# A change to a kernel

A Trainium2 kernel in raw Bass. Each change is traced through the code before it is run; then its result is given, and at the end why.

## The inputs

From the reference program:

~~~python
kernel_name = 'mk_early_fusion_d1_tok_img1024_r4_230333'
~~~

The reference program's inputs, by name, type and shape:

~~~text
x: float32 [64, 3, 96, 96]
txt: float32 [64, 32, 256]
L0_tok_W_lin: float32 [256, 768]
L0_tok_b_lin: float32 [256]
L0_tok_class_token: float32 [1, 1, 256]
L0_tok_position_embeddings: float32 [1, 37, 256]
L0_attn_W_dq: float32 [256, 64]
L0_attn_W_uq: float32 [64, 256]
L0_attn_q_ln_g: float32 [64]
L0_attn_q_ln_b: float32 [64]
L0_attn_W_dkv: float32 [256, 64]
L0_attn_W_ukv: float32 [64, 512]
L0_attn_kv_ln_g: float32 [64]
L0_attn_kv_ln_b: float32 [64]
L0_attn_W_o: float32 [256, 256]
L0_ffn_w12: float32 [8, 1024, 256]
L0_ffn_w3: float32 [8, 256, 512]
L0_ffn_gate_w: float32 [8, 256]
~~~

## The kernel

This version passes the check below. Parts that the changes do not touch are left out, as marked.

~~~python
import concourse.bass as bass
from concourse import mybir
from contextlib import ExitStack
P = 128
BATCH, IMG, TXT = 64, 36, 32
S = 1 + IMG + TXT
TOKENS = BATCH * S
D = 256
F = 768
FK = F // P
DK = D // P
IMG_TOKENS = BATCH * IMG
IMG_TILES = IMG_TOKENS // P
HEADS, DH = 16, 16
GROUPS = 4
UNITS = HEADS // GROUPS
PROJ = D // 4
E = 8
# ... lines 19 to 21 left out
TILES = (TOKENS * TOP - E) // P + E
# ... lines 23 to 27 left out
MASKED = -1e30
def build(nc, patches, txt, w_lin, base_rows, pos, w_down, gamma, beta, w_uq, w_ukv, w_o, w12, w3, gate, out):
# ... lines 30 to 33 left out
    AX = mybir.AxisListType
# ... lines 35 to 37 left out
    with ctx:
# ... lines 39 to 46 left out
        W12 = sb(ctx, "W12", [P, E * DK * 2 * HID])
        W3 = sb(ctx, "W3", [P, E * HK * D])
        rows = sb(ctx, "rows", [S, BATCH, REC])
        scores_all = sb(ctx, "scores_all", [S, BATCH, E])
        ident = sb(ctx, "ident", [P, P])
        weights_in = sem("weights_in")
        consts_ready = sem("consts_ready")
        embed_and_block(nc, ctx, sb, ps, sem, locals())
        route_and_experts(nc, ctx, sb, ps, sem, locals())
def after(eng, semaphore, value):
    if not (isinstance(value, int) and value <= 0):
        eng.wait_ge(semaphore, value)
# ... lines 59 to 67 left out
def embed(nc, sb, ps, sem, env):
    ALU, ACT = env["ALU"], env["ACT"]
    patches, out, emb_rows, slot_rows = env["patches"], env["out"], env["emb_rows"], env["slot_rows"]
    W12, W3, ident, weights_in, consts_ready = (env[n] for n in ("W12", "W3", "ident", "weights_in", "consts_ready"))
    base_sb, pos_sb, w_down_sb, gamma_sb, beta_sb = (env[n] for n in ("base_sb", "pos_sb", "w_down_sb", "gamma_sb", "beta_sb"))
    w_qk, w_v, w_o_sb, gate_sb, minus_half, zero_rows = (env[n] for n in ("w_qk", "w_v", "w_o_sb", "gate_sb", "minus_half", "zero_rows"))
    h_in, v_sb, small_in, pads_cleared = (env[n] for n in ("h_in", "v_sb", "small_in", "pads_cleared"))
    with ExitStack() as ctx:
# ... lines 76 to 87 left out
        def _(sp):
            sp.dma_start(w_lin_sb[:, :, :], env["w_lin"].rearrange("(k p) d -> p k d", p=P)).then_inc(w_lin_in, 16)
            for t in range(IMG_TILES):
# ... lines 91 to 95 left out
                if t == 0:
                    sp.dma_start(base_sb[:, :], env["base_rows"]).then_inc(small_in, 16)
                    sp.dma_start(pos_sb[:, :], env["pos"]).then_inc(small_in, 16)
                    sp.dma_start(w_down_sb[:, :, :],
# ... lines 100 to 103 left out
                    spread = w_qk[:, :, :].rearrange("p u (g d) -> p (u g) d", g=GROUPS)
                    sp.dma_start(spread[0:PROJ, :, 0:DH],
                                 env["w_uq"].rearrange("p (h d) -> p h d", d=DH)).then_inc(small_in, 16)
                    sp.dma_start(spread[PROJ:P, :, 0:DH],
                                 env["w_ukv"][:, 0:D].rearrange("p (h d) -> p h d", d=DH)).then_inc(small_in, 16)
# ... lines 109 to 116 left out
        def _(pool):
            pool.memset(w_qk[:, :, :], 0.0).then_inc(zeros_made, 1)
            pool.memset(zero_rows[:, :], 0.0).then_inc(zeros_made, 1)
            pool.memset(minus_half[:, :], -0.5).then_inc(consts_ready, 1)
            for n in range(2):
                pool.memset(v_sb[n][:, :, :], 1.0).then_inc(consts_ready, 1)
            pool.memset(ident[:, :], 0.0).then_inc(consts_ready, 1)
            pool.wait_ge(consts_ready, 4)
            pool.affine_select(out=ident[:, :], in_=ident[:, :], compare_op=ALU.not_equal, fill=1.0, base=0,
                               pattern=[[-1, P]], channel_multiplier=1).then_inc(consts_ready, 1)
            pool.wait_ge(zeros_made, 2)
            for t in range(0, TILES, 4):
                pool.dma_start(slot_rows[t * P:(t + 4) * P, :].rearrange("(n p) c -> p n c", p=P),
                               zero_rows[:, :].unsqueeze(1).to_broadcast([P, 4, REC])).then_inc(pads_cleared, 16)
            pool.dma_start(out[TOKENS:OUT_ROWS, :], zero_rows[:, 0:D]).then_inc(pads_cleared, 16)
        @block.scalar
        def _(act):
            for e in range(E):
                act.dma_start(W12[:, e * DK * 2 * HID:(e + 1) * DK * 2 * HID].rearrange("p (k h) -> p k h", k=DK),
# ... lines 136 to 138 left out
            for t in range(IMG_TILES):
# ... lines 140 to 142 left out
                act.activation(emb_sb[t % 2][:, :], ps_emb[t % 2], ACT.Copy).then_inc(emb_copied, 1)
# ... lines 144 to 146 left out
        def _(pe):
            pe.wait_ge(consts_ready, 5)
            pe.wait_ge(w_lin_in, 16)
            for t in range(IMG_TILES):
# ... lines 151 to 153 left out
                for k in range(FK):
                    mm = pe.matmul(ps_emb[t % 2], patch_sb[t % 2][:, k, :], w_lin_sb[:, k, :],
                                   start=(k == 0), stop=(k == FK - 1))
                mm.then_inc(emb_mm, 1)
def embed_and_block(nc, outer, sb, ps, sem, env):
    fp32, ALU, ACT, AX = env["fp32"], env["ALU"], env["ACT"], env["AX"]
    patches, txt, out = env["patches"], env["txt"], env["out"]
    emb_rows, slot_rows = env["emb_rows"], env["slot_rows"]
    W12, W3, rows, scores_all, ident = (env[n] for n in ("W12", "W3", "rows", "scores_all", "ident"))
    weights_in, consts_ready = env["weights_in"], env["consts_ready"]
    ctx = ExitStack()
    with ctx:
        base_sb = sb(ctx, "base_sb", [1 + IMG, D])
        pos_sb = sb(ctx, "pos_sb", [1 + IMG, D])
        w_down_sb = sb(ctx, "w_down_sb", [P, DK, P])
        gamma_sb = sb(ctx, "gamma_sb", [P, 1])
        beta_sb = sb(ctx, "beta_sb", [P, 1])
        w_qk = sb(ctx, "w_qk", [P, UNITS, P])
        w_v = sb(ctx, "w_v", [P, D])
        w_o_sb = sb(ctx, "w_o_sb", [P, DK, D])
        gate_sb = sb(ctx, "gate_sb", [P, DK, E])
        minus_half = sb(ctx, "minus_half", [S, 2])
        zero_rows = sb(ctx, "zero_rows", [P, REC])
        small_in = sem("small_in")
        pads_cleared = sem("pads_cleared")
        h_in = [sb(ctx, f"h_in{n}", [S, D]) for n in range(2)]
        v_sb = [sb(ctx, f"v_sb{n}", [S, HEADS, DH + 1]) for n in range(2)]
        embed(nc, sb, ps, sem, {**env, **locals()})
        stats1 = sb(ctx, "stats1", [S, 6])
        mv1 = sb(ctx, "mv1", [S, 2])
        rstd1 = sb(ctx, "rstd1", [S, 1])
        xn = sb(ctx, "xn", [S, D])
        xn_t = sb(ctx, "xn_t", [P, DK, S])
        stats_c = sb(ctx, "stats_c", [S, 2, 6])
        mv_c = sb(ctx, "mv_c", [S, 2, 2])
        rstd_c = sb(ctx, "rstd_c", [S, 2])
        cn = sb(ctx, "cn", [S, P])
        c_t = [sb(ctx, f"c_t{n}", [P, S]) for n in range(2)]
        q_t = sb(ctx, "q_t", [P, UNITS, S])
        k_t = sb(ctx, "k_t", [P, UNITS, S])
        probs = [sb(ctx, f"probs{n}", [S, HEADS, S]) for n in range(2)]
        zeros_out = sb(ctx, "zeros_out", [S, HEADS, S])
        row_max = sb(ctx, "row_max", [S, HEADS])
        p_t = [sb(ctx, f"p_t{n}", [S, UNITS * S]) for n in range(2)]
        inv_sum = sb(ctx, "inv_sum", [S, HEADS])
        o_norm = sb(ctx, "o_norm", [S, HEADS, DH])
        o_t = sb(ctx, "o_t", [P, DK, S])
        h_out = [sb(ctx, f"h_out{n}", [S, D]) for n in range(2)]
        stats2 = sb(ctx, "stats2", [S, 6])
        mv2 = sb(ctx, "mv2", [S, 2])
        rstd2 = sb(ctx, "rstd2", [S, 1])
        xn2 = sb(ctx, "xn2", [S, D])
        xn2_t = sb(ctx, "xn2_t", [P, DK, S])
        ps_scores = ps(ctx, "ps_scores", [P, GROUPS, 512])
        ps_pt = [ps(ctx, f"ps_pt{n}", [P, 512]) for n in range(2)]
        ps_in = ps(ctx, "ps_in", [P, 512])
        ps_out = ps(ctx, "ps_out", [P, 512])
        ps_xt = ps_in[:, 0:DK * S].rearrange("p (k s) -> p k s", k=DK)
        ps_down = ps_in[0:S, 144:144 + P]
        ps_ct = ps_in[:, 280:280 + S]
# ... lines 214 to 221 stand in the diff
        h_kept = sem("h_kept")
        stats1_done, mv1_done, rstd1_done = sem("stats1_done"), sem("mv1_done"), sem("rstd1_done")
        xn_ready = sem("xn_ready")
        xt_done, xt_copied = sem("xt_done"), sem("xt_copied")
        down_done = sem("down_done")
        stats_c_done, mv_c_done, rstd_c_done = sem("stats_c_done"), sem("mv_c_done"), sem("rstd_c_done")
        cn_ready = sem("cn_ready")
        ct_done, ct_copied = sem("ct_done"), sem("ct_copied")
        qk_done, qk_copied = sem("qk_done"), sem("qk_copied")
        v_done, v_copied = sem("v_done"), sem("v_copied")
        scores_done, scores_copied = sem("scores_done"), sem("scores_copied")
        causal_done = sem("causal_done")
        zero_marked, zero_masked, max_done, shifted, exp_done = (
            sem("zero_marked"), sem("zero_masked"), sem("max_done"), sem("shifted"), sem("exp_done"))
        pt_done, pt_copied, pv_unit = sem("pt_done"), sem("pt_copied"), sem("pv_unit")
        inv_done, o_ready = sem("inv_done"), sem("o_ready")
        ot_done, ot_copied, wo_done = sem("ot_done"), sem("ot_copied"), sem("wo_done")
        h_out_ready = sem("h_out_ready")
        h_stored = [sem(f"h_stored{n}") for n in range(2)]
        stats2_done, mv2_done, rstd2_done = sem("stats2_done"), sem("mv2_done"), sem("rstd2_done")
        aggr1, aggr2, aggr_c = sem("aggr1"), sem("aggr2"), sem("aggr_c")
# ... lines 243 to 249 stand in the diff
        def _(sp):
            def load(b, par):
                after(sp, xn_ready, b - 1)
                after(sp, h_kept, b - 1)
                if isinstance(b, int):
                    img, text = emb_rows[b * IMG:(b + 1) * IMG, :], txt[b * TXT:(b + 1) * TXT, :]
                else:
                    img, text = emb_rows[bass.ds(b * IMG, IMG), :], txt[bass.ds(b * TXT, TXT), :]
                sp.dma_start(h_in[par][0:1, :], zero_rows[0:1, 0:D]).then_inc(loaded[par], 16)
                sp.dma_start(h_in[par][1:1 + IMG, :], img).then_inc(loaded[par], 16)
                sp.dma_start(h_in[par][1 + IMG:S, :], text).then_inc(loaded[par], 16)
            def store(b, par):
                sp.wait_ge(h_out_ready, b + 1)
                dst = out[b * S:(b + 1) * S, :] if isinstance(b, int) else out[bass.ds(b * S, S), :]
                sp.dma_start(dst, h_out[par][:, :]).then_inc(h_stored[par], 16)
            def body(s, par, active):
                if active(0):
                    load(s, par)
                if active(4):
                    store(s - 4, par)
            peeled = run_steps(sp, body, HEAD, END, BATCH)
            for s in range(END, ALL):
                peeled(s, BATCH)
            for n in range(2):
                sp.wait_ge(h_stored[n], 16 * (BATCH // 2))
            sp.wait_ge(pads_cleared, 16 * (TILES // 4 + 1))
        @block.gpsimd
        def _(pool):
            masked = pool.to_reg(MASKED)
            def body(s, par, active):
                if active(0):
                    pool.wait_ge(mv1_done, s + 1)
                    after(pool, xn_ready, s)
# ... lines 283 to 288 stand in the diff
                    pool.tensor_tensor(rstd2[:, :], mv2[:, 1:2], minus_half[:, 0:1], ALU.pow).then_inc(rstd2_done, 1)
                if active(0):
                    pool.wait_ge(mv_c_done, s + 1)
                    after(pool, cn_ready, s)
                    pool.tensor_tensor(rstd_c[:, :], mv_c[:, :, 1], minus_half[:, :], ALU.pow).then_inc(rstd_c_done, 1)
# ... lines 294 to 305 stand in the diff
            for s in range(END, ALL):
                peeled(s, BATCH)
# ... lines 308 to 321 stand in the diff
                                   ACT.Copy).then_inc(qk_copied, 1)
                if active(2):
                    act.wait_ge(v_done, s - 1)
# ... lines 325 to 358 stand in the diff
                        mm = pe.transpose(ps_ot[:, k, :],
                                          o_norm[:, k * (P // DH):(k + 1) * (P // DH), :].rearrange("p h d -> p (h d)"),
                                          ident[0:S, 0:S])
                    mm.then_inc(ot_done, 1)
                if active(0):
                    pe.wait_ge(xn_ready, s + 1)
                    after(pe, ct_copied, s)
# ... lines 366 to 376 stand in the diff
                    ct = c_t[1 - par]
                    for u in range(UNITS):
                        pe.matmul(ps_scores[:, 0, u * S:(u + 1) * S], w_qk[0:PROJ, u, :], ct[0:PROJ, :],
                                  start=True, stop=True)
# ... lines 381 to 445 stand in the diff
        @block.vector
        def _(dve):
            dve.wait_ge(small_in, 16 * SMALL)
            dve.tensor_tensor(base_sb[:, :], base_sb[:, :], pos_sb[:, :], ALU.add).then_inc(base_ready, 1)
            dve.wait_ge(base_ready, 1)
            def body(s, par, active):
# ... lines 452 to 481 stand in the diff
                                      ALU.mult).then_inc(xn_ready, 1)
                if active(4):
                    b = s - 4
                    dve.wait_ge(wo_done, b + 1)
                    after(dve, h_stored[par], 16 * (b // 2) if isinstance(b, int) else (b - par) * 8)
                    hs = (rows[:, b, 0:D] if isinstance(b, int)
                          else rows[:, bass.ds(b, 1), 0:D].rearrange("p a d -> p (a d)"))
                    dve.tensor_tensor(h_out[par][:, :], ps_wo, hs, ALU.add).then_inc(h_out_ready, 1)
                    dve.wait_ge(h_out_ready, b + 1)
# ... lines 491 to 498 stand in the diff
                    dve.tensor_scalar(mv2[:, 1:2], mv2[:, 1:2], EPS, None, ALU.add).then_inc(mv2_done, 1)
                if active(0):
                    dve.wait_ge(down_done, s + 1)
                    for n in range(2):
                        stat = dve.bn_stats(stats_c[:, n, :], ps_down[:, n * PROJ:(n + 1) * PROJ])
# ... lines 504 to 525 stand in the diff
                    for n in range(2):
                        last = dve.tensor_scalar(cn[:, n * PROJ:(n + 1) * PROJ],
# ... lines 528 to 535 stand in the diff
                    dve.tensor_copy(dst, ps_gate).then_inc(gate_copied, 1)
            peeled = run_steps(dve, body, HEAD, END, BATCH)
            for s in range(END, ALL):
                peeled(s, BATCH)
def route_and_experts(nc, outer, sb, ps, sem, env):
    fp32, i32, ALU, ACT, AX = env["fp32"], env["i32"], env["ALU"], env["ACT"], env["AX"]
    out, slot_rows = env["out"], env["slot_rows"]
    W12, W3, rows, scores_all, ident = (env[n] for n in ("W12", "W3", "rows", "scores_all", "ident"))
    weights_in = env["weights_in"]
    ctx = ExitStack()
    with ctx:
        tie_rank = sb(ctx, "tie_rank", [S, E])
        before = sb(ctx, "before", [S, S])
        ones = sb(ctx, "ones", [S, S])
        iota_i = sb(ctx, "iota_i", [P, P], i32)
        token_i = sb(ctx, "token_i", [S, BATCH], i32)
        first = [sb(ctx, f"first{n}", [S, BATCH, E]) for n in range(TOP)]
        work = sb(ctx, "work", [S, BATCH, E])
        work2 = sb(ctx, "work2", [S, BATCH, E])
        rest = sb(ctx, "rest", [S, BATCH, E])
        top = [sb(ctx, f"top{n}", [S, BATCH]) for n in range(TOP)]
        small = sb(ctx, "small", [S, BATCH])
        both = sb(ctx, "both", [S, BATCH, E])
        running = sb(ctx, "running", [S, BATCH, E])
        count_i = sb(ctx, "count_i", [S, E], i32)
        tiles_f = sb(ctx, "tiles_f", [S, E])
        tile_end = sb(ctx, "tile_end", [S, E])
        tile_start = sb(ctx, "tile_start", [S, E])
        slot_f = sb(ctx, "slot_f", [S, TOP, BATCH])
        slot_i = sb(ctx, "slot_i", [S, TOP, BATCH], i32)
        tile_no = sb(ctx, "tile_no", [1, TILES])
        tile_expert = sb(ctx, "tile_expert", [1, TILES])
        tile_expert_i = sb(ctx, "tile_expert_i", [1, TILES], i32)
        trash_row = sb(ctx, "trash_row", [P, 1])
        my_slot = [sb(ctx, f"my_slot{n}", [P, 1]) for n in range(2)]
        x_in = [sb(ctx, f"x_in{n}", [P, REC]) for n in range(2)]
        x_t = [sb(ctx, f"x_t{n}", [P, DK, P]) for n in range(2)]
        gated = sb(ctx, "gated", [P, HID])
        hidden = [sb(ctx, f"hidden{n}", [P, HID]) for n in range(2)]
        hidden_t = [sb(ctx, f"hidden_t{n}", [P, HK, P]) for n in range(1)]
# ... lines 576 to 581 left out
        ps_xt = ps(ctx, "ps_xt_moe", [P, DK, P])
# ... lines 583 to 594 left out
        xt_done, xt_copied = sem("moe_xt_done"), sem("moe_xt_copied")
# ... lines 596 to 602 left out
        HEAD, END, ALL = 4, TILES, TILES + 2
        block = ctx.enter_context(nc.Block())
        @block.gpsimd
        def _(pool):
            pool.iota(token_i[:, :], pattern=[[S, BATCH]], base=1, channel_multiplier=1).then_inc(made, 1)
            pool.iota(iota_i[:, 0:E], pattern=[[-1, E]], base=E, channel_multiplier=0).then_inc(made, 1)
            pool.iota(iota_i[:, E:E + TILES], pattern=[[1, TILES]], base=0, channel_multiplier=0).then_inc(made, 1)
            pool.iota(iota_i[:, P - 1:P], pattern=[[0, 1]], base=0, channel_multiplier=1).then_inc(made, 1)
            pool.memset(ones[:, :], 1.0).then_inc(made, 1)
            pool.wait_ge(made, 5)
            pool.affine_select(out=before[:, :], in_=ones[:, :], compare_op=ALU.is_gt, fill=0.0, base=0,
                               pattern=[[1, S]], channel_multiplier=-1).then_inc(made, 1)
            pool.wait_ge(slots_ready, 1)
            for b in range(BATCH):
# ... lines 617 to 620 left out
            last_row = pool.to_reg(OUT_ROWS - 1)
            def body(s, par, active):
                if active(2):
                    t = s - 2
                    added = 16 * t if isinstance(t, int) else pool.to_reg(t * 16)
                    done = t + 1 if isinstance(t, int) else pool.to_reg(t + 1)
                    pool.wait_ge(slots_ready, 1)
                    after(pool, y_added, added)
                    pool.wait_ge(y_ready, done)
                    pool.wait_ge(dest_known, done)
                    pool.indirect_dma_start(
                        out=out[:, :], out_offset=bass.IndirectOffsetOnAxis(ap=dest[par][:, 0:1], axis=0),
                        in_=y_sb[par][:, :], in_offset=None, bounds_check=last_row,
                        compute_op=ALU.add).then_inc(y_added, 16)
            peeled = run_steps(pool, body, HEAD, END, TILES)
            for s in range(END, ALL):
# ... lines 637 to 639 left out
        def _(sp):
            sp.wait_ge(scattered, 16 * BATCH * TOP)
            def body(s, par, active):
                if active(0):
                    after(sp, xt_done, s - 1)
                    after(sp, dest_known, s - 1)
                    after(sp, weight_known, s - 1)
                    src = slot_rows[s * P:(s + 1) * P, :] if isinstance(s, int) else slot_rows[bass.ds(s * P, P), :]
                    sp.dma_start(x_in[par][:, :], src).then_inc(x_loaded[par], 16)
            peeled = run_steps(sp, body, HEAD, END, TILES)
        @block.vector
        def _(dve):
# ... lines 652 to 656 left out
            def per_expert(ap):
                return ap.unsqueeze(2).to_broadcast([S, BATCH, E])
            dve.wait_ge(made, 6)
            link(dve.tensor_copy(tie_rank[:, :], iota_i[0:S, 0:E]))
            link(dve.tensor_copy(tile_no[:, :], iota_i[0:1, E:E + TILES]))
            link(dve.tensor_scalar(trash_row[:, :], iota_i[:, P - 1:P], float(TOKENS + 1), None, ALU.add))
            for n in range(2):
                link(dve.tensor_scalar(my_slot[n][:, :], iota_i[:, P - 1:P], float(n * P), None, ALU.add))
            ranks = tie_rank[:, :].unsqueeze(1).to_broadcast([S, BATCH, E])
            scores = scores_all
            for n in range(TOP):
                link(dve.tensor_reduce(top[n][:, :], scores[:, :, :], AX.X, ALU.max))
                link(dve.tensor_tensor(work[:, :, :], scores[:, :, :], per_expert(top[n][:, :]), ALU.is_equal))
                link(dve.tensor_tensor(work[:, :, :], work[:, :, :], ranks, ALU.mult))
                link(dve.tensor_reduce(small[:, :], work[:, :, :], AX.X, ALU.max))
                link(dve.tensor_tensor(first[n][:, :, :], work[:, :, :], per_expert(small[:, :]), ALU.is_equal))
                if n == 0:
                    link(dve.scalar_tensor_tensor(rest[:, :, :], first[0][:, :, :], MASKED, scores_all[:, :, :],
                                                  ALU.mult, ALU.add))
                    scores = rest
            dve.tensor_tensor(both[:, :, :], first[0][:, :, :], first[1][:, :, :], ALU.add).then_inc(both_ready, 1)
            dve.tensor_tensor(small[:, :], top[1][:, :], top[0][:, :], ALU.subtract).then_inc(gap_ready, 1)
            dve.wait_ge(gap_exp, 1)
            link(dve.tensor_scalar(top[0][:, :], small[:, :], 1.0, None, ALU.add))
            link(dve.reciprocal(top[1][:, :], top[0][:, :]))
            link(dve.tensor_copy(rows[:, :, REC_P1], top[1][:, :]))
            link(dve.tensor_tensor(rows[:, :, REC_P2], top[1][:, :], small[:, :], ALU.mult))
            link(dve.tensor_copy(rows[:, :, REC_ID], token_i[:, :]))
            dve.wait_ge(prefix_done, 1)
            link(dve.tensor_copy(work[:, :, :], ps_total.rearrange("p (b e) -> p b e", e=E)))
            for e in range(E):
                link(dve.tensor_tensor_scan(running[:, :, e], work[:, :, e], work[:, :, e], 0.0, ALU.bypass, ALU.add)
                     if False else dve.tensor_tensor_scan(running[:, :, e], ones[:, 0:BATCH], work[:, :, e], 0.0,
                                                          ALU.mult, ALU.add))
            link(dve.tensor_scalar(count_i[:, :], running[:, BATCH - 1, :], float(P - 1), None, ALU.add))
            link(dve.tensor_scalar(count_i[:, :], count_i[:, :], P.bit_length() - 1, None, ALU.arith_shift_right))
            link(dve.tensor_copy(tiles_f[:, :], count_i[:, :]))
            link(dve.tensor_tensor_scan(tile_end[:, :], ones[:, 0:E], tiles_f[:, :], 0.0, ALU.mult, ALU.add))
            link(dve.tensor_tensor(tile_start[:, :], tile_end[:, :], tiles_f[:, :], ALU.subtract))
            link(dve.tensor_scalar(tiles_f[:, :], tile_start[:, :], float(P), None, ALU.mult))
            link(dve.tensor_tensor(work2[:, :, :], running[:, :, :], work[:, :, :], ALU.subtract))
            link(dve.tensor_tensor(work2[:, :, :], work2[:, :, :], ps_prefix.rearrange("p (b e) -> p b e", e=E), ALU.add))
            link(dve.tensor_tensor(work2[:, :, :], work2[:, :, :],
                                   tiles_f[:, :].unsqueeze(1).to_broadcast([S, BATCH, E]), ALU.add))
            for n in range(TOP):
                link(dve.tensor_tensor(work[:, :, :], work2[:, :, :], first[n][:, :, :], ALU.mult))
                link(dve.tensor_reduce(slot_f[:, n, :], work[:, :, :], AX.X, ALU.add))
            link(dve.tensor_copy(rows[:, :, REC_SLOT], slot_f[:, 0, :]))
            dve.tensor_copy(slot_i[:, :, :], slot_f[:, :, :]).then_inc(slots_ready, 1)
            link(dve.tensor_scalar(tile_expert[:, :], tile_no[:, :], tile_start[0:1, 1:2], None, ALU.is_ge))
            for e in range(2, E):
                link(dve.scalar_tensor_tensor(tile_expert[:, :], tile_no[:, :], tile_start[0:1, e:e + 1],
                                              tile_expert[:, :], ALU.is_ge, ALU.add))
            dve.tensor_copy(tile_expert_i[:, :], tile_expert[:, :]).then_inc(tile_expert_ready, 1)
            def body(s, par, active):
                if active(1):
                    t = s - 1
                    x, mine = x_in[1 - par], my_slot[1 - par]
                    dve.wait_ge(x_loaded[1 - par], 16 * (t // 2 + 1) if isinstance(t, int) else (t - (1 - par) + 2) * 8)
                    after(dve, slot_moved, t - 1)
                    after(dve, weight_known, t)
                    after(dve, dest_known, t)
                    dve.tensor_scalar(is_first[:, :], x[:, REC_SLOT:REC_SLOT + 1], mine[:, 0:1], None,
                                      ALU.is_equal).then_inc(first_known, 1)
                    dve.wait_ge(first_known, t + 1)
                    dve.tensor_scalar(second_p[:, :], is_first[:, :], 0.0, x[:, REC_P2:REC_P2 + 1], ALU.is_equal,
                                      ALU.mult).then_inc(second_known, 1)
                    dve.tensor_scalar(pad_row[:, :], x[:, REC_ID:REC_ID + 1], 0.0, trash_row[:, 0:1], ALU.is_equal,
                                      ALU.mult).then_inc(pad_known, 1)
                    dve.tensor_scalar(mine[:, :], mine[:, :], float(2 * P), None, ALU.add).then_inc(slot_moved, 1)
                    dve.wait_ge(second_known, t + 1)
                    dve.scalar_tensor_tensor(weight[1 - par][:, :], is_first[:, :], x[:, REC_P1:REC_P1 + 1],
                                             second_p[:, :], ALU.mult, ALU.add).then_inc(weight_known, 1)
                    dve.wait_ge(pad_known, t + 1)
                    after(dve, y_added, 16 * (t - 1) if isinstance(t, int) else (t - 1) * 16)
                    dve.scalar_tensor_tensor(dest[1 - par][:, :], pad_row[:, :], -1.0, x[:, REC_ID:REC_ID + 1],
                                             ALU.add, ALU.add).then_inc(dest_known, 1)
                if active(2):
# ... lines 735 to 737 left out
                    after(dve, y_added, 16 * (t - 1) if isinstance(t, int) else (t - 1) * 16)
                    dve.tensor_scalar(y_sb[par][:, :], ps_y[:, 0:D], weight[par][:, 0:1], None,
                                      ALU.mult).then_inc(y_ready, 1)
                if active(1):
                    t = s - 1
                    dve.wait_ge(silu_done, t + 1)
                    after(dve, ht_done, t - 1)
                    dve.tensor_tensor(hidden[1 - par][:, :], gated[:, :], ps_h[1 - par][:, 1, :],
                                      ALU.mult).then_inc(hidden_ready, 1)
            peeled = run_steps(dve, body, HEAD, END, TILES)
            for s in range(END, ALL):
                peeled(s, TILES)
        @block.scalar
        def _(act):
            act.wait_ge(gap_ready, 1)
            act.activation(small[:, :], small[:, :], ACT.Exp).then_inc(gap_exp, 1)
            def body(s, par, active):
                if active(0):
                    act.wait_ge(xt_done, s + 1)
                    after(act, h_done, s - 1)
                    act.activation(x_t[par][:, :, :], ps_xt[:, :, :], ACT.Copy).then_inc(xt_copied, 1)
                if active(2):
                    act.wait_ge(ht_done, s - 1)
                    act.activation(hidden_t[0][:, :, :], ps_ht[:, :, :], ACT.Copy).then_inc(ht_copied, 1)
                if active(1):
                    act.wait_ge(h_done, s)
                    after(act, hidden_ready, s - 1)
                    act.activation(gated[:, :], ps_h[1 - par][:, 0, :], ACT.Silu).then_inc(silu_done, 1)
            peeled = run_steps(act, body, HEAD, END, TILES)
            for s in range(END, ALL):
                peeled(s, TILES)
        @block.tensor
        def _(pe):
# ... lines 771 to 777 left out
            pe.wait_ge(weights_in, 16 * 2 * E)
            def body(s, par, active):
                if active(0):
                    pe.wait_ge(x_loaded[par], 16 * (s // 2 + 1) if isinstance(s, int) else (s - par + 2) * 8)
                    after(pe, xt_copied, s)
                    for k in range(DK):
                        mm = pe.transpose(ps_xt[:, k, :], x_in[par][:, k * P:(k + 1) * P], ident[:, :])
                    mm.then_inc(xt_done, 1)
                if active(2):
                    pe.wait_ge(hidden_ready, s - 1)
                    for c in range(HK):
                        mm = pe.transpose(ps_ht[:, c, :], hidden[par][:, c * P:(c + 1) * P], ident[:, :])
                    mm.then_inc(ht_done, 1)
                if active(1):
                    t = s - 1
                    e = expert_of(t)
                    pe.wait_ge(xt_copied, t + 1)
                    after(pe, hidden_ready, t - 1)
                    for half in range(2):
                        for k in range(DK):
                            mm = pe.matmul(ps_h[1 - par][:, half, :], x_t[1 - par][:, k, :],
                                           W12[:, bass.ds(e * (DK * 2 * HID) + (k * 2 + half) * HID, HID)],
                                           start=(k == 0), stop=(k == DK - 1))
                    mm.then_inc(h_done, 1)
                if active(2):
# ... lines 803 to 805 left out
                    after(pe, y_ready, t)
                    for c in range(HK):
                        mm = pe.matmul(ps_y[:, 0:D], hidden_t[0][:, c, :],
                                       W3[:, bass.ds(e * (HK * D) + c * D, D)],
                                       start=(c == 0), stop=(c == HK - 1))
                    mm.then_inc(y_done, 1)
            def expert_of(t):
                at = tile_expert_i[0:1, t:t + 1] if isinstance(t, int) else tile_expert_i[0:1, bass.ds(t, 1)]
                return pe.value_load(at, min_val=0, max_val=E - 1)
            peeled = run_steps(pe, body, HEAD, END, TILES)
            for s in range(END, ALL):
# ... lines 817 to 850 left out
~~~

## The check

Each version is built for the chip and then run in the instruction-level simulator with its race detector on. The run must end, and the outputs must be finite and agree with the reference within bounds. A version can fail by a data race, a semaphore race, a deadlock, NaN or inf, wrong values, a read of memory that it has not written, or a refusal by the build. The simulator fills memory that was never written with NaN and refuses most reads of bytes that still belong to an earlier tile. The race detector takes semaphore waits and drains, with what follows from them, as order. Queue order serves between TensorE's matmuls and transposes, except in the row-tile case below; on another engine it does not order a compute instruction's write after an earlier compute instruction's read, whatever the distance. It also counts as data races, when nothing orders them, two engines on one PSUM bank and 32-partition quadrant, reads included; two matmuls from different row tiles of one tiling mode into one bank and quadrant; and two Pool instructions in which different Q7 cores both read or both write the same 16 partitions, the cores being counted from each operand's start partition. A wait on an engine's compute instruction covers its earlier compute instructions. Most reads of SBUF or PSUM bytes last written under another tensor's name are refused, padding included.

## Change 1, to the kernel above

~~~diff
--- before.py
+++ after.py
@@ -214,8 +214,8 @@
         ps_o = ps_out[0:S, 0:HEADS * (DH + 1)].rearrange("p (h d) -> p h d", h=HEADS)
         ps_ot = ps_out[:, 0:DK * S].rearrange("p (k s) -> p k s", k=DK)
         ps_wo = ps_out[0:S, 144:144 + D]
-        ps_x2t = ps_out[:, 0:DK * S].rearrange("p (k s) -> p k s", k=DK)
-        ps_gate = ps_out[0:S, 144:144 + E]
+        ps_x2t = ps_scores[:, 3, 0:DK * S].rearrange("p (k s) -> p k s", k=DK)
+        ps_gate = ps_scores[0:S, 3, 144:144 + E]
         base_ready = sem("base_ready")
         loaded = [sem(f"loaded{n}") for n in range(2)]
         h_ready = sem("h_ready")
@@ -243,7 +243,7 @@
         xn2_ready, row_kept = sem("xn2_ready"), sem("row_kept")
         x2t_done, x2t_copied, gate_done, gate_copied = (
             sem("x2t_done"), sem("x2t_copied"), sem("gate_done"), sem("gate_copied"))
-        HEAD, END, ALL = 6, BATCH, BATCH + 4
+        HEAD, END, ALL = 8, BATCH, BATCH + 5
         SMALL = 10
         block = ctx.enter_context(nc.Block())
         @block.sync
@@ -283,6 +283,13 @@
                     pool.tensor_tensor(rstd1[:, :], mv1[:, 1:2], minus_half[:, 0:1], ALU.pow).then_inc(rstd1_done, 1)
                     pool.wait_ge(h_ready, s + 1)
                     pool.tensor_copy(batch_rows(s), h_in[par][:, :].unsqueeze(1)).then_inc(h_kept, 1)
+                if active(2):
+                    copied = s - 1 if isinstance(s, int) else pool.to_reg(s - 1)
+                    pool.wait_ge(consts_ready, 5)
+                    pool.wait_ge(scores_copied, copied)
+                    pr = probs[par]
+                    pool.affine_select(out=pr[:, :, :], in_=pr[:, :, :], compare_op=ALU.is_ge, fill=masked, base=0,
+                                       pattern=[[0, HEADS], [-1, S]], channel_multiplier=1).then_inc(causal_done, 1)
                 if active(4):
                     pool.wait_ge(mv2_done, s - 3)
                     after(pool, xn2_ready, s - 4)
@@ -294,12 +301,6 @@
                 if active(4):
                     pool.wait_ge(xn2_ready, s - 3)
                     pool.tensor_copy(batch_rows(s - 4), xn2[:, :].unsqueeze(1)).then_inc(row_kept, 1)
-                if active(1):
-                    pool.wait_ge(consts_ready, 5)
-                    pool.wait_ge(scores_copied, s)
-                    pr = probs[1 - par]
-                    pool.affine_select(out=pr[:, :, :], in_=pr[:, :, :], compare_op=ALU.is_ge, fill=masked, base=0,
-                                       pattern=[[0, HEADS], [-1, S]], channel_multiplier=1).then_inc(causal_done, 1)
             def batch_rows(b):
                 return rows[:, b:b + 1, 0:D] if isinstance(b, int) else rows[:, bass.ds(b, 1), 0:D]
             peeled = run_steps(pool, body, HEAD, END, BATCH)
@@ -308,14 +309,34 @@
         @block.scalar
         def _(act):
             def body(s, par, active):
+                if active(2):
+                    act.wait_ge(scores_done, s - 1)
+                    after(act, pt_done, (s - 3) * UNITS)
+                    act.activation(probs[par][:, :, :].rearrange("p (g u) s -> p g (u s)", g=GROUPS),
+                                   ps_scores[0:S, :, 0:UNITS * S], ACT.Copy).then_inc(scores_copied, 1)
                 if active(4):
                     act.wait_ge(ot_done, s - 3)
                     act.activation(o_t[:, :, :], ps_ot, ACT.Copy).then_inc(ot_copied, 1)
                 if active(0):
                     act.wait_ge(xt_done, s + 1)
                     act.activation(xn_t[:, :, :], ps_xt, ACT.Copy).then_inc(xt_copied, 1)
+                def copy_turned(u):
+                    n = (s - 3) * UNITS + u
+                    act.wait_ge(pt_done, n + 1)
+                    after(act, pv_unit, n - 1)
+                    act.activation(p_t[u % 2][:, :], ps_pt[u % 2][0:S, 0:UNITS * S], ACT.Copy).then_inc(pt_copied, 1)
+                if active(3):
+                    copy_turned(0)
+                    copy_turned(1)
+                if active(5):
+                    act.wait_ge(x2t_done, s - 4)
+                    act.activation(xn2_t[:, :, :], ps_x2t, ACT.Copy).then_inc(x2t_copied, 1)
+                if active(3):
+                    copy_turned(2)
+                    copy_turned(3)
                 if active(1):
                     act.wait_ge(qk_done, s)
+                    after(act, scores_done, s - 1)
                     act.activation(q_t[:, :, :], ps_scores[:, 0, 0:UNITS * S].rearrange("p (u s) -> p u s", u=UNITS),
                                    ACT.Copy)
                     act.activation(k_t[:, :, :], ps_scores[:, 1, 0:UNITS * S].rearrange("p (u s) -> p u s", u=UNITS),
@@ -325,34 +346,29 @@
                     after(act, pv_unit, (s - 3) * UNITS)
                     act.activation(v_sb[par][:, :, 0:DH], ps_scores[0:S, 2, 0:D].rearrange("p (h d) -> p h d", h=HEADS),
                                    ACT.Copy).then_inc(v_copied, 1)
-                if active(4):
-                    act.wait_ge(x2t_done, s - 3)
-                    act.activation(xn2_t[:, :, :], ps_x2t, ACT.Copy).then_inc(x2t_copied, 1)
+                    act.wait_ge(shifted, s - 1)
+                    act.activation(probs[par][:, :, :], probs[par][:, :, :], ACT.Exp,
+                                   scale=float(DH) ** -0.5).then_inc(exp_done, 1)
                 if active(0):
                     act.wait_ge(ct_done, s + 1)
                     after(act, v_done, s - 1)
                     act.activation(c_t[par][:, :], ps_ct, ACT.Identity, bias=beta_sb[:, 0:1],
                                    scale=gamma_sb[:, 0:1]).then_inc(ct_copied, 1)
-                if active(3):
-                    for u in range(UNITS):
-                        n = (s - 3) * UNITS + u
-                        act.wait_ge(pt_done, n + 1)
-                        after(act, pv_unit, n - 1)
-                        act.activation(p_t[u % 2][:, :], ps_pt[u % 2][0:S, 0:UNITS * S], ACT.Copy).then_inc(pt_copied, 1)
-                if active(1):
-                    act.wait_ge(scores_done, s)
-                    act.activation(probs[1 - par][:, :, :].rearrange("p (g u) s -> p g (u s)", g=GROUPS),
-                                   ps_scores[0:S, :, 0:UNITS * S], ACT.Copy).then_inc(scores_copied, 1)
-                if active(2):
-                    act.wait_ge(shifted, s - 1)
-                    act.activation(probs[par][:, :, :], probs[par][:, :, :], ACT.Exp,
-                                   scale=float(DH) ** -0.5).then_inc(exp_done, 1)
             peeled = run_steps(act, body, HEAD, END, BATCH)
             for s in range(END, ALL):
                 peeled(s, BATCH)
         @block.tensor
         def _(pe):
             def body(s, par, active):
+                if active(2):
+                    pe.wait_ge(qk_copied, s - 1)
+                    after(pe, v_copied, s - 2)
+                    after(pe, gate_copied, s - 5)
+                    for u in range(UNITS):
+                        for g in range(GROUPS):
+                            mm = pe.matmul(ps_scores[0:S, g, u * S:(u + 1) * S], q_t[32 * g:32 * g + DH, u, :],
+                                           k_t[32 * g:32 * g + DH, u, :], start=True, stop=True)
+                    mm.then_inc(scores_done, 1)
                 if active(4):
                     pe.wait_ge(o_ready, s - 3)
                     for k in range(DK):
@@ -366,11 +382,49 @@
                     for k in range(DK):
                         mm = pe.transpose(ps_xt[:, k, :], xn[:, k * P:(k + 1) * P], ident[0:S, 0:S])
                     mm.then_inc(xt_done, 1)
+                def turn(u):
+                    n = (s - 3) * UNITS + u
+                    if u == 0:
+                        pe.wait_ge(exp_done, s - 2)
+                    after(pe, pt_copied, n - 1)
+                    for g in range(GROUPS):
+                        mm = pe.transpose(ps_pt[u % 2][0:S, g * S:(g + 1) * S], probs[1 - par][:, g * UNITS + u, :],
+                                          ident[0:S, 0:S])
+                    mm.then_inc(pt_done, 1)
+                def times_v(u):
+                    n = (s - 3) * UNITS + u
+                    if u == 0:
+                        pe.wait_ge(v_copied, s - 2)
+                        after(pe, h_out_ready, s - 3)
+                    pe.wait_ge(pt_copied, n + 1)
+                    for g in range(GROUPS):
+                        mm = pe.matmul(ps_o[:, u * GROUPS + g, :], p_t[u % 2][:, g * S:(g + 1) * S],
+                                       v_sb[1 - par][:, u * GROUPS + g, :], start=True, stop=True)
+                    mm.then_inc(pv_unit, 1)
+                if active(3):
+                    turn(0)
+                    turn(1)
                 if active(4):
                     pe.wait_ge(ot_copied, s - 3)
                     for k in range(DK):
                         mm = pe.matmul(ps_wo, o_t[:, k, :], w_o_sb[:, k, :], start=(k == 0), stop=(k == DK - 1))
                     mm.then_inc(wo_done, 1)
+                if active(5):
+                    pe.wait_ge(xn2_ready, s - 4)
+                    after(pe, scores_copied, s - 1)
+                    for k in range(DK):
+                        mm = pe.transpose(ps_x2t[:, k, :], xn2[:, k * P:(k + 1) * P], ident[0:S, 0:S])
+                    mm.then_inc(x2t_done, 1)
+                if active(0):
+                    pe.wait_ge(xt_copied, s + 1)
+                    for k in range(DK):
+                        mm = pe.matmul(ps_down, xn_t[:, k, :], w_down_sb[:, k, :], start=(k == 0), stop=(k == DK - 1))
+                    mm.then_inc(down_done, 1)
+                if active(3):
+                    times_v(0)
+                    turn(2)
+                    times_v(1)
+                    turn(3)
                 if active(1):
                     pe.wait_ge(ct_copied, s)
                     after(pe, scores_copied, s - 1)
@@ -381,65 +435,21 @@
                         mm = pe.matmul(ps_scores[:, 1, u * S:(u + 1) * S], w_qk[PROJ:P, u, :], ct[PROJ:P, :],
                                        start=True, stop=True)
                     mm.then_inc(qk_done, 1)
-                if active(2):
-                    after(pe, scores_copied, s - 1)
+                if active(3):
+                    times_v(2)
+                    times_v(3)
+                if active(2):
+                    pe.wait_ge(scores_copied, s - 1)
                     pe.matmul(ps_scores[0:S, 2, 0:D], c_t[par][PROJ:P, :], w_v[PROJ:P, :],
                               start=True, stop=True).then_inc(v_done, 1)
-                if active(0):
-                    pe.wait_ge(xt_copied, s + 1)
-                    for k in range(DK):
-                        mm = pe.matmul(ps_down, xn_t[:, k, :], w_down_sb[:, k, :], start=(k == 0), stop=(k == DK - 1))
-                    mm.then_inc(down_done, 1)
-                if active(4):
-                    pe.wait_ge(xn2_ready, s - 3)
-                    for k in range(DK):
-                        mm = pe.transpose(ps_x2t[:, k, :], xn2[:, k * P:(k + 1) * P], ident[0:S, 0:S])
-                    mm.then_inc(x2t_done, 1)
-                if active(0):
-                    pe.wait_ge(cn_ready, s + 1)
-                    pe.transpose(ps_ct, cn[:, :], ident[0:S, 0:S]).then_inc(ct_done, 1)
-                if active(4):
-                    pe.wait_ge(x2t_copied, s - 3)
+                if active(5):
+                    pe.wait_ge(x2t_copied, s - 4)
                     for k in range(DK):
                         mm = pe.matmul(ps_gate, xn2_t[:, k, :], gate_sb[:, k, :], start=(k == 0), stop=(k == DK - 1))
                     mm.then_inc(gate_done, 1)
-                if active(3):
-                    pr, v = probs[1 - par], v_sb[1 - par]
-                    def turn(u):
-                        n = (s - 3) * UNITS + u
-                        if u == 0:
-                            pe.wait_ge(exp_done, s - 2)
-                        after(pe, pt_copied, n - 1)
-                        for g in range(GROUPS):
-                            mm = pe.transpose(ps_pt[u % 2][0:S, g * S:(g + 1) * S], pr[:, g * UNITS + u, :],
-                                              ident[0:S, 0:S])
-                        mm.then_inc(pt_done, 1)
-                    def times_v(u):
-                        n = (s - 3) * UNITS + u
-                        if u == 0:
-                            pe.wait_ge(v_copied, s - 2)
-                            after(pe, gate_copied, s - 3)
-                        pe.wait_ge(pt_copied, n + 1)
-                        for g in range(GROUPS):
-                            mm = pe.matmul(ps_o[:, u * GROUPS + g, :], p_t[u % 2][:, g * S:(g + 1) * S],
-                                           v[:, u * GROUPS + g, :], start=True, stop=True)
-                        mm.then_inc(pv_unit, 1)
-                    turn(0)
-                    turn(1)
-                    times_v(0)
-                    turn(2)
-                    times_v(1)
-                    turn(3)
-                    times_v(2)
-                    times_v(3)
-                if active(1):
-                    pe.wait_ge(qk_copied, s)
-                    after(pe, v_copied, s - 1)
-                    for u in range(UNITS):
-                        for g in range(GROUPS):
-                            mm = pe.matmul(ps_scores[0:S, g, u * S:(u + 1) * S], q_t[32 * g:32 * g + DH, u, :],
-                                           k_t[32 * g:32 * g + DH, u, :], start=True, stop=True)
-                    mm.then_inc(scores_done, 1)
+                if active(0):
+                    pe.wait_ge(cn_ready, s + 1)
+                    pe.transpose(ps_ct, cn[:, :], ident[0:S, 0:S]).then_inc(ct_done, 1)
             peeled = run_steps(pe, body, HEAD, END, BATCH)
             for s in range(END, ALL):
                 peeled(s, BATCH)
@@ -452,30 +462,23 @@
                 if active(4):
                     dve.wait_ge(pv_unit, (s - 3) * UNITS)
                     dve.reciprocal(inv_sum[:, :], ps_o[:, :, DH]).then_inc(inv_done, 1)
+                if active(0):
+                    dve.wait_ge(loaded[par], 48 * (s // 2 + 1) if isinstance(s, int) else (s - par + 2) * 24)
+                    h = h_in[par]
+                    dve.tensor_tensor(h[0:1 + IMG, :], h[0:1 + IMG, :], base_sb[:, :], ALU.add).then_inc(h_ready, 1)
+                if active(0):
+                    dve.wait_ge(h_ready, s + 1)
+                    dve.bn_stats(stats1[:, :], h_in[par][:, :]).then_inc(stats1_done, 1)
+                    dve.wait_ge(stats1_done, s + 1)
+                if active(4):
                     dve.wait_ge(inv_done, s - 3)
                     dve.tensor_tensor(o_norm[:, :, :], ps_o[:, :, 0:DH],
                                       inv_sum[:, :].unsqueeze(2).to_broadcast([S, HEADS, DH]),
                                       ALU.mult).then_inc(o_ready, 1)
                 if active(0):
-                    dve.wait_ge(loaded[par], 48 * (s // 2 + 1) if isinstance(s, int) else (s - par + 2) * 24)
-                    h = h_in[par]
-                    dve.tensor_tensor(h[0:1 + IMG, :], h[0:1 + IMG, :], base_sb[:, :], ALU.add).then_inc(h_ready, 1)
-                    dve.wait_ge(h_ready, s + 1)
-                    dve.bn_stats(stats1[:, :], h[:, :]).then_inc(stats1_done, 1)
-                    dve.wait_ge(stats1_done, s + 1)
-                if active(2):
-                    dve.wait_ge(causal_done, s - 1)
-                    dve.tensor_scalar(zeros_out[:, :, :], probs[par][:, :, :], 0.0, MASKED, ALU.is_equal,
-                                      ALU.mult).then_inc(zero_marked, 1)
-                if active(0):
                     dve.bn_aggr(mv1[:, :], stats1[:, :]).then_inc(aggr1, 1)
                     dve.wait_ge(aggr1, s + 1)
                     dve.tensor_scalar(mv1[:, 1:2], mv1[:, 1:2], EPS, None, ALU.add).then_inc(mv1_done, 1)
-                if active(2):
-                    dve.wait_ge(zero_marked, s - 1)
-                    dve.tensor_tensor(probs[par][:, :, :], probs[par][:, :, :], zeros_out[:, :, :],
-                                      ALU.add).then_inc(zero_masked, 1)
-                if active(0):
                     dve.wait_ge(rstd1_done, s + 1)
                     after(dve, xt_done, s)
                     dve.tensor_scalar(xn[:, :], h_in[par][:, :], mv1[:, 0:1], rstd1[:, 0:1], ALU.subtract,
@@ -491,8 +494,9 @@
                     dve.bn_stats(stats2[:, :], h_out[par][:, :]).then_inc(stats2_done, 1)
                     dve.wait_ge(stats2_done, b + 1)
                 if active(2):
-                    dve.wait_ge(zero_masked, s - 1)
-                    dve.tensor_reduce(row_max[:, :], probs[par][:, :, :], AX.X, ALU.max).then_inc(max_done, 1)
+                    dve.wait_ge(causal_done, s - 1)
+                    dve.tensor_scalar(zeros_out[:, :, :], probs[par][:, :, :], 0.0, MASKED, ALU.is_equal,
+                                      ALU.mult).then_inc(zero_marked, 1)
                 if active(4):
                     dve.bn_aggr(mv2[:, :], stats2[:, :]).then_inc(aggr2, 1)
                     dve.wait_ge(aggr2, s - 3)
@@ -504,22 +508,18 @@
                     stat.then_inc(stats_c_done, 1)
                     dve.wait_ge(stats_c_done, s + 1)
                 if active(2):
-                    dve.wait_ge(max_done, s - 1)
-                    dve.tensor_tensor(probs[par][:, :, :], probs[par][:, :, :],
-                                      row_max[:, :].unsqueeze(2).to_broadcast([S, HEADS, S]),
-                                      ALU.subtract).then_inc(shifted, 1)
+                    dve.wait_ge(zero_marked, s - 1)
+                    dve.tensor_tensor(probs[par][:, :, :], probs[par][:, :, :], zeros_out[:, :, :],
+                                      ALU.add).then_inc(zero_masked, 1)
                 if active(0):
                     for n in range(2):
                         stat = dve.bn_aggr(mv_c[:, n, :], stats_c[:, n, :])
                     stat.then_inc(aggr_c, 1)
                     dve.wait_ge(aggr_c, s + 1)
                     dve.tensor_scalar(mv_c[:, :, 1], mv_c[:, :, 1], EPS, None, ALU.add).then_inc(mv_c_done, 1)
-                if active(4):
-                    dve.wait_ge(rstd2_done, s - 3)
-                    after(dve, x2t_done, s - 4)
-                    after(dve, row_kept, s - 4)
-                    dve.tensor_scalar(xn2[:, :], h_out[par][:, :], mv2[:, 0:1], rstd2[:, 0:1], ALU.subtract,
-                                      ALU.mult).then_inc(xn2_ready, 1)
+                if active(2):
+                    dve.wait_ge(zero_masked, s - 1)
+                    dve.tensor_reduce(row_max[:, :], probs[par][:, :, :], AX.X, ALU.max).then_inc(max_done, 1)
                 if active(0):
                     dve.wait_ge(rstd_c_done, s + 1)
                     after(dve, ct_done, s)
@@ -528,8 +528,19 @@
                                                  ps_down[:, n * PROJ:(n + 1) * PROJ], mv_c[:, n, 0:1],
                                                  rstd_c[:, n:n + 1], ALU.subtract, ALU.mult)
                     last.then_inc(cn_ready, 1)
-                if active(4):
-                    b = s - 4
+                if active(2):
+                    dve.wait_ge(max_done, s - 1)
+                    dve.tensor_tensor(probs[par][:, :, :], probs[par][:, :, :],
+                                      row_max[:, :].unsqueeze(2).to_broadcast([S, HEADS, S]),
+                                      ALU.subtract).then_inc(shifted, 1)
+                if active(4):
+                    dve.wait_ge(rstd2_done, s - 3)
+                    after(dve, x2t_done, s - 4)
+                    after(dve, row_kept, s - 4)
+                    dve.tensor_scalar(xn2[:, :], h_out[par][:, :], mv2[:, 0:1], rstd2[:, 0:1], ALU.subtract,
+                                      ALU.mult).then_inc(xn2_ready, 1)
+                if active(5):
+                    b = s - 5
                     dve.wait_ge(gate_done, b + 1)
                     dst = (scores_all[:, b, :] if isinstance(b, int)
                            else scores_all[:, bass.ds(b, 1), :].rearrange("p a e -> p (a e)"))
~~~

### Trace

1. The diff, hunk by hunk.
 - `ps_x2t` and `ps_gate` move from `ps_out` to bank 3 of `ps_scores`, columns 0..137 and 144..151.
 - `HEAD, END, ALL` become 8, 64, 69.
 - Pool: the causal select moves from `active(1)` to `active(2)`, on `probs[par]`.
 - ACT: the scores copy moves to `active(2)`, `p_t` copies are split, the `xn2_t` copy moves to `active(5)`, Exp moves up, and q/k copies gain `after(act, scores_done, s - 1)`.
 - PE: scores move to `active(2)`, and x2t and gate move to `active(5)`. `turn` and `times_v` are interleaved with other work, and `times_v(0)` waits on `h_out_ready` in place of `gate_copied`.
 - DVE: softmax parts are spread out, xn2 moves later, and the gate copy moves to `active(5)`.

2. Scores and their inputs. At step s PE waits `qk_copied, s - 1`, `v_copied, s - 2` and `gate_copied, s - 5`. Batch s-2 had its qk in step s-1, which makes `qk_copied` number s-1. The v of batch s-3, made in step s-1, gives number s-2. The gate of batch s-6, made in step s-1, gives number s-5. At s=2 these are 1, 0 and -3. At s=10 they are 9, 8 and 5. All four banks are free when scores are written.

3. Are q_t and k_t overwritten while scores read them? ACT copies batch s-1 after `scores_done, s - 1`, the number of batch s-2 in the same step. At s=10 that is 9, so the reads have ended.

4. probs[par]. ACT writes batch s-2 after `pt_done, (s - 3) * UNITS`. Batch s-4 was the last user, and its last turn is number (s-3)*4. At s=4 that is 4, the turns of batch 0. Pool waits `scores_copied` s-1, DVE waits `causal_done, s - 1`, Exp waits `shifted, s - 1`, and turn waits `exp_done, s - 2` one step later. The chain is complete.

5. Bank 3 in a middle trip, s=10. PE writes scores of batch 8, and ACT copies them (`scores_copied` 9). PE's x2t of batch 5 waits `after(pe, scores_copied, s - 1)`, which is 9. ACT reads after `x2t_done` 6. PE's gate waits `x2t_copied` 6, DVE reads after `gate_done` 6, and scores in step 11 wait `gate_copied` 6. ACT's q, k and v copies touch banks 0, 1 and 2 while DVE reads bank 3. Does any pair of engines share a bank and quadrant unordered here? None does. Of the four score row groups, only g=3 writes bank 3, and x2t is a separate operation behind the copy.

6. `ps_out`. ot of batch s-4 waits `o_ready, s - 3`, wo waits `ot_copied, s - 3`, and `times_v(0)` waits `h_out_ready, s - 3`, which DVE raises after reading `ps_wo`. The reciprocal of the next step waits for all four `pv_unit` counts. Since gate no longer uses this bank, the removed `gate_copied` wait guards nothing here. `ps_in` keeps its chain xt_copied, cn_ready, ct_copied.

7. p_t and v_sb. `copy_turned(u)` waits `pv_unit, n - 1`, covering unit n-2. For u=2 this is `times_v(0)`, which PE issues before `turn(2)`; for u=3 it is `times_v(1)`, before `turn(3)`. No cycle forms. ACT's q/k copy wants qk, which PE reaches after `turn(3)`, and `turn(3)` needs only copy 1. v_sb[par] waits `pv_unit, (s - 3) * UNITS`, the units of batch s-4.

8. DVE scratch. `row_max` and `zeros_out` are rewritten one step after their last same-engine read. Queue order does not cover that, but the intervening waits on later DVE increments do: `zero_masked, s - 1` precedes `row_max`, and `wo_done` work with `stats2_done` or `h_ready` precedes `zeros_out`. xn2 of batch s-4 is written after `x2t_done, s - 4` and `row_kept, s - 4`, both about batch s-5. PE's x2t of batch s-5 sits early in the same step and needs xn2 only from the step before. `rstd2` on Pool keeps its `xn2_ready, s - 4`.

9. Cross-engine order in a middle step. DVE needs `causal_done` s-1 before the down statistics; Pool reaches the select after `mv1_done` and `h_ready`, both earlier on DVE; ACT's scores copy is first in its step and PE's scores are first in theirs. PE's xt needs `xn_ready`, which does not need this step's softmax. `h_out_ready` for `times_v(0)` needs wo, issued before. Steady steps advance.

10. Operands. Pool's select stays in SBUF; PSUM reads are by ACT and DVE; the gate output spans 8 fp32 columns in one bank. Space does not grow. 8..63 is 56 steps, even, so parity holds.

11. The tail. Peeled steps run for s in 64..68. `scores_copied` rises once per `active(2)`, whose last step is s=65 (batch 63), for a total of 64. x2t runs under `active(5)` up to s=68. Which value does its wait `after(pe, scores_copied, s - 1)` take? At s=64 it is 63, and at s=65 it is 64; both are reached. At s=66 (batch 61) it is 65. `after` drops the wait only if `isinstance(value, int) and value <= 0`, so `wait_ge(scores_copied, 65)` is emitted. No 65th increment exists.

12. Could the left-out `run_steps` give an extra copy? If `active(2)` held at s=66, the scores would wait `qk_copied` 65 and hang as well. Batches end at 64, as the store waits `16 * (BATCH // 2)` show. PE stops at s=66 before x2t; at that point `x2t_done` is 61. ACT waits there for `x2t_done` 62, and DVE's xn2 of batch 62 waits for the same value. Everything behind stalls.

13. Some of the other tail waits: `gate_copied, s - 5` is used only to s=65 (60); qk's `scores_copied, s - 1` to s=64 (63); DVE's `x2t_done, s - 4` to s=67 (63, from batch 62). These have producers in range; x2t's wait is the only one past its count.

14. Weighing. No race appears in the head or the loop, and bank 3 is ordered in every full step. The wait for 65 on a semaphore that ends at 64 is certain on every schedule. The forecast is a deadlock in step 66 on the TensorE queue.

Verdict before the run: it deadlocks (chance of passing: 3 in 100).

### Result

The version deadlocked.

~~~text
DeadlockException: Deadlock detected!
simulate(): machine quiescent with 11 timeline(s) still parked — deadlock:
  The program has branches, so an instruction said to be still to come may never run.
  Core 0: PE is stuck at I-2051 (Matmult, kernel.py:416): scores_copied (Sem135) is 64 and must be >= 65. Everything found on this core that adds to it has run; ACT I-1063 (Activation, kernel.py:315) is the last in program order.
  Core 0: DVE is stuck at I-2637 (EventSemaphore, just before kernel.py:540): x2t_done (Sem161) is 61 and must be >= 62. PE I-2052 (Matmult, kernel.py:416) would add 1, but comes 1 instruction after I-2051, where PE is stuck; 2 more instructions would add to it.
  Core 0: ACT is stuck at I-1094 (Activation, kernel.py:333): x2t_done (Sem161) is 61 and must be >= 62. PE I-2052 (Matmult, kernel.py:416) would add 1, but comes 1 instruction after I-2051, where PE is stuck; 2 more instructions would add to it.
  Core 0: SP is stuck at I-525 (DMACopy, kernel.py:264): h_out_ready (Sem150) is 63 and must be >= 64. DVE I-2647 (TensorTensor, kernel.py:492) would add 1, but comes 6 instructions after I-2637, where DVE is stuck.
  Core 0: PL is stuck at I-731 (TensorCop
~~~

## Trying a fix

Step 11 found it: at s=66 `after(pe, scores_copied, s - 1)` demands 65, the value PE is stuck on at I-2051, while Sem135 ends at 64. DVE and ACT at `x2t_done` 61 are step 12's stall. The bound must stop at `BATCH`.

~~~diff
--- before.py
+++ after.py
@@ -412,5 +412,6 @@
                 if active(5):
                     pe.wait_ge(xn2_ready, s - 4)
-                    after(pe, scores_copied, s - 1)
+                    after(pe, scores_copied, min(s - 1, BATCH) if isinstance(s, int) else s - 1)
+                    after(pe, gate_copied, s - 5)
                     for k in range(DK):
                         mm = pe.transpose(ps_x2t[:, k, :], xn2[:, k * P:(k + 1) * P], ident[0:S, 0:S])
~~~

Steps 66 to 68 now ask for 64 copies, a reached count. The deadlock also hid a race: at s=68 neither scores nor ot run, so nothing orders x2t's bank 3 write behind DVE's gate read of batch 62. The added wait asks for `gate_copied` 63, raised in DVE's step 67 and independent of step 68, so no cycle forms. In the loop it repeats the scores' wait. An unseen steady-state race is the remaining risk. Chance of passing: 88 in 100.

The patched version passed the check.

The run confirms that the deadlock is gone and nothing else fails; it was not run on a chip. The patch cures the fault and gives up no part of the change. "The bound must stop at `BATCH`" is too strong: PE already waits for 64 at s=65, so leaving the wait out from s=66 would do. The `gate_copied` wait repeats existing order up to s=67. At s=68 it closes a race by the code, which no run tested alone.

## Why change 1 failed

The deciding rule comes from the code: `after` drops only targets of zero or less, so one above the producer's final count is emitted and never met. In the starting kernel the transpose block wrote `ps_out` and had no wait on `scores_copied`, so the tail could not overrun.

Bank 3 has a second rule: its next writer must follow DVE's read of `ps_gate`. `after(pe, gate_copied, s - 5)` supplies this once the scores block stops at s=65. At s=66 and s=67 `pe.wait_ge(o_ready, s - 3)` already covers DVE's previous gate copy; at s=68 nothing else does (no run tested this alone).

A chip would hang too: the Trainium skill's page "Debugging Trainium Hangs" names unsatisfiable semaphore waits as a cause.

The trace in hindsight. The forecast of a deadlock was right, by the real cause. Step 11 decided it, and steps 11 and 12 hold against the message. Step 13 noted that the scores block's `gate_copied` wait ends at s=65 but did not ask what then guards bank 3. Step 12 leaned partly on the left-out `run_steps`; the message's final count and last adder settle that doubt. The hang also shows that the loop reached the tail, as step 9 argued.

To carry over. When a stage is moved later in a software pipeline and waits on an earlier stage's semaphore by step number, compute the target in each drain step against the producer's final count. Check also which waits vanish when the earlier stages stop being active.
